# A change to a kernel

A Trainium2 kernel in raw Bass. Each change is traced through the code before it is run; then its result is given, and at the end why.

## The inputs

The reference program's inputs, by name, type and shape:

~~~text
x: float32 [50000, 128]
src: int32 [50000]
dst: int32 [50000]
L0_gnn_coeffs_t: float32 [3]
L0_gnn_lin_weight: float32 [3, 128, 128]
L0_gnn_lin_bias: float32 [3, 128]
L0_gnn_att_src: float32 [3, 1, 4, 32]
L0_gnn_att_dst: float32 [3, 1, 4, 32]
L1_gnn_W1: float32 [256, 128]
L1_gnn_b1: float32 [128]
L1_gnn_W2: float32 [128, 1]
L1_gnn_b2: float32 [1]
L1_gnn_Wl: float32 [128, 128]
L1_gnn_bl: float32 [128]
~~~

## The kernel

This version passes the check below. Parts that the changes do not touch are left out, as marked.

~~~python
import concourse.bass as bass
from concourse import mybir
from contextlib import ExitStack
F32 = mybir.dt.float32
I32 = mybir.dt.int32
ALU = mybir.AluOpType
ACT = mybir.ActivationFunctionType
AX = mybir.AxisListType
P = 128
N = 50000
E = 50000
D = 128
HEADS = 4
CH = D // HEADS
SLICES = 3
EPS = 1e-5
SLOPE = 0.2
BIG = 1e38
EC = 14
T = 2 * EC * -(-E // (P * 2 * EC))
ECHUNKS = T // EC
SLOTS = EC + 1
SRC_BUFS = 4
PAD_DST = P * T - 1
SKIP = 1 << 17
LAST_FULL = (P - 1) * T
REST = E - LAST_FULL
NC = 10
NB = 6
NB_OUT = 10
NCHUNKS = N // (P * NC)
TAIL = N - NCHUNKS * P * NC
NGROUP = 3
NGROUPS = -(-NC // NGROUP)
assert SRC_BUFS == 4 and ECHUNKS % SRC_BUFS == 0 and NGROUPS == 4
assert 0 < T - NCHUNKS * NC <= NGROUP
XT = D + HEADS
XD = D + HEADS
HW = D + 2
# ... lines 40 to 45 stand in the diff
    eng.wait_ge(sem, value)
def wait_apart(eng, past, sem, value):
    wait_past(eng, sem, value)
    if not isinstance(value, int):
        eng.sem_inc(past, 1)
class Chunk:
    def __init__(self, c, buf, turn, parts=P, tiles=NC):
        self.c, self.buf, self.turn, self.parts, self.tiles = c, buf, turn, parts, tiles
    def rows(self, table, cols):
        if self.parts == P:
            part = table[bass.ds(self.c * (P * NC), P * NC), cols]
        else:
            part = table[NCHUNKS * P * NC:N, cols]
        return part.rearrange("(p j) f -> p j f", p=self.parts)
    def group(self, g):
        return self.c * NGROUPS + g, g % 2, g * NGROUP, min(NGROUP, self.tiles - g * NGROUP)
    def groups(self):
        return -(-self.tiles // NGROUP)
def uses(buf, buffers):
    return len(range(buf, NCHUNKS + 1, buffers))
def node_chunks(eng, body, lead, buffers):
    def at(c):
        if 0 <= c < NCHUNKS:
            return Chunk(c, c % buffers, c // buffers)
        return Chunk(c, c % buffers, c // buffers, parts=TAIL, tiles=1) if c == NCHUNKS else None
    turns = (NCHUNKS - lead) // buffers
    for c in range(-lead, buffers):
        body(*(at(c + i) for i in range(lead + 1)))
    with eng.Fori(1, turns) as k:
        for h in range(buffers):
            body(*(Chunk(buffers * k + (h + i), (h + i) % buffers, k + (h + i) // buffers) for i in range(lead + 1)))
    for c in range(buffers * turns, NCHUNKS + 1):
        body(*(at(c + i) for i in range(lead + 1)))
LAG = 3
assert ((NCHUNKS - 2) // NB * NB + 2 - LAG + NB) * NC <= T + 2 * EC
# ... lines 81 to 128 left out
    def sb(self, name, shape, dt=F32):
        return self.ctx.enter_context(self.nc.sbuf_tensor(name, shape, dt))
# ... lines 131 to 137 left out
class Const:
    def __init__(self, m):
        self.ident = m.sb("ident", [P, P])
        self.ones = m.sb("ones", [P, P])
        self.before = m.sb("before", [P, P])
# ... lines 143 to 159 left out
        self.pool_past = m.sem("pool_past")
        self.sp_past = m.sem("sp_past")
        self.trash = m.sb("trash", [P, 1])
# ... lines 163 to 171 left out
class First:
# ... lines 173 to 181 left out
    def pick(self, pool, k, by_src, c, b):
        wait_apart(pool, k.pool_past, self.ready, c + 1)
        for j in range(EC):
            pool.indirect_dma_start(self.rows[b][:, j, :], None, by_src[:, :],
                                    bass.IndirectOffsetOnAxis(self.at[b][:, j:j + 1], 0)).then_inc(self.picked[b], 16)
class Joint:
    W = D + HEADS
    def __init__(self, m):
# ... lines 190 to 194 left out
        self.same = [m.sb(f"j_same{i}", [P, 2, P]) for i in range(2)]
# ... lines 196 to 199 left out
        self.cnt = m.sb("j_cnt", [P, 2])
# ... lines 201 to 203 left out
    def keys(self, v, k, e, link):
# ... lines 205 to 209 left out
        link(v.tensor_tensor(flat[:, 0:1], first, last, op=ALU.is_equal))
        v.tensor_tensor(flat[:, 1:2], flat[:, 0:1], k.trash[:, :], op=ALU.mult)
# ... lines 212 to 215 left out
    def matches(self, v, k, key_rows, link):
        key, flat, cnt, far, edge0 = self.key, self.flat, self.cnt, self.far, self.edge0
        for i in range(2):
            link(v.tensor_scalar(self.same[i][:, :, :], key_rows, key[:, i:i + 1], None, op0=ALU.is_equal))
        for i in range(2):
            v.tensor_scalar(self.pen[i][:, :, :], self.same[i][:, :, :], -1.0, BIG, op0=ALU.add, op1=ALU.mult)
        v.tensor_reduce(cnt[:, 1:2], self.same[1][:, 0, :], AX.X, ALU.max)
        link(v.tensor_tensor(self.scrap[:, :], self.same[0][:, 0, :], k.upto[:, :], op=ALU.mult))
        v.tensor_scalar(edge0[:, :], k.trash[:, :], float(1 - N), float(T), op0=ALU.add, op1=ALU.mult)
        link(v.tensor_reduce(cnt[:, 0:1], self.scrap[:, :], AX.X, ALU.add))
        v.tensor_scalar(flat[:, 3:4], cnt[:, 1:2], -1.0, 1.0, op0=ALU.mult, op1=ALU.add)
        v.tensor_tensor(edge0[:, :], edge0[:, :], self.head_len[:, :], op=ALU.subtract)
        link(v.tensor_scalar(flat[:, 0:1], cnt[:, 0:1], 1.0, None, op0=ALU.is_equal))
        link(v.tensor_tensor(flat[:, 1:2], flat[:, 3:4], flat[:, 2:3], op=ALU.mult))
        for i in range(2):
            ins = v.scalar_tensor_tensor(out=far[:, i:i + 1], in0=key[:, i:i + 1], scalar=-float(SKIP), in1=flat[:, i:i + 1],
                                         op0=ALU.add, op1=ALU.mult)
        link(v.scalar_tensor_tensor(out=edge0[:, :], in0=edge0[:, :], scalar=-float(SKIP), in1=flat[:, 2:3],
                                    op0=ALU.add, op1=ALU.mult))
        for i in range(2):
            v.tensor_scalar(self.put[i][:, :], far[:, i:i + 1], float(SKIP), None, op0=ALU.add)
        link(v.tensor_scalar(self.h_put[:, :], edge0[:, :], float(SKIP), None, op0=ALU.add))
# ... lines 238 to 250 left out
def opening(nc, m, k, e, src, dst, flag, coeffs, lin_weight, lin_bias, att_src, att_dst, w1, b1, w2, b2, wl, bl):
    ahead = m.sb("ahead", [P, 1], I32)
# ... lines 253 to 261 left out
    with nc.Block(no_gpsimd_drain=True) as block:
        @block.sync
        def _(sp):
            wait_apart(sp, k.sp_past, blank, 1)
# ... lines 266 to 269 left out
            with nc.allow_non_contiguous_dma(reason="the last edge of every row, once"):
                sp.dma_start(ahead[1:EVEN + 1, :], rows(dst)[0:EVEN, T - 1:T]).then_inc(dst_in, 16)
                sp.dma_start(ahead[EVEN + 1:P, :], rows(dst)[EVEN:P - 1, T - 1:T]).then_inc(dst_in, 16)
# ... lines 273 to 276 left out
            wait_apart(sp, k.sp_past, src_in, 48)
        @block.scalar
        def _(act):
# ... lines 280 to 297 left out
        def _(pool):
            wait_apart(pool, k.pool_past, k.filled, 1)
            nc.gpsimd.affine_select(out=k.ident[:, :], in_=k.ones[:, :], pattern=[[-1, P]], compare_op=ALU.is_equal,
                                    fill=0.0, base=0, channel_multiplier=1).then_inc(k.drawn, 1)
            nc.gpsimd.affine_select(out=k.before[:, :], in_=k.ones[:, :], pattern=[[1, P]], compare_op=ALU.is_gt,
                                    fill=0.0, base=0, channel_multiplier=-1).then_inc(k.drawn, 1)
            nc.gpsimd.affine_select(out=k.upto[:, :], in_=k.ones[:, :], pattern=[[-1, P]], compare_op=ALU.is_ge,
                                    fill=0.0, base=0, channel_multiplier=1).then_inc(k.drawn, 1)
            nc.gpsimd.iota(k.trash[:, :], pattern=[[0, 1]], base=N, channel_multiplier=1,
                           allow_small_or_imprecise_dtypes=True).then_inc(k.drawn, 1)
            wait_apart(pool, k.pool_past, k.drawn, 4)
        @block.vector
        def _(v):
# ... lines 311 to 313 left out
            v.memset(ahead[0:1, :], 0).then_inc(blank, 1)
            v.memset(k.ones[:, :], 1.0).then_inc(k.filled, 1)
            v.memset(k.eps[:, :], EPS).then_inc(k.filled, 1)
            v.wait_ge(dst_in, 16 * 5)
            v.tensor_copy(ahead_f[:, :], ahead[:, :])
# ... lines 319 to 323 left out
            v.tensor_reduce(fall[:, :], falls[:, :], AX.X, ALU.max).then_inc(step, 1)
# ... lines 325 to 329 left out
        def _(pe):
            pe.wait_ge(step, 3)
            pe.matmul(ps_f[0:1, 0:1], fall[:, :], k.ones[:, 0:1], start=True, stop=True).then_inc(counted, 1)
def edges_sorted(nc, m, k, e, flag, by_low, by_dst):
# ... lines 334 to 351 left out
    with nc.Block(no_gpsimd_drain=True) as block:
        @block.gpsimd
        def _(pool):
            with pool.If(pool.value_load(flag[0:1, 0:1], min_val=0, max_val=P) != 0):
                nc.gpsimd.iota(number_i[:, :], pattern=[[1, RADIX]], base=0, channel_multiplier=0).then_inc(numbered, 1)
                for n, radix, table in passes:
                    with pool.Fori(0, T) as t:
                        wait_apart(pool, k.pool_past, ready, n * T + t + 1)
                        pool.indirect_dma_start(table[:, :], bass.IndirectOffsetOnAxis(at_i[:, 0:1], 0), pair[:, :],
                                                None).then_inc(sent, 16)
                        wait_apart(pool, k.pool_past, sent, 16 * (n * T + t + 1))
                        pool.sem_inc(taken, 1)
        @block.sync
        def _(sp):
            with sp.If(sp.value_load(flag[0:1, 0:1], min_val=0, max_val=P) != 0):
                for n, radix, table in passes:
                    wait_apart(sp, k.sp_past, taken, (n + 1) * T)
                    sp.dma_start(pairs[:, :, :], table.rearrange("(p t) two -> p t two", t=T)).then_inc(back, 16)
                    wait_apart(sp, k.sp_past, back, 16 * (n + 1))
        @block.tensor
        def _(pe):
            with pe.If(pe.value_load(flag[0:1, 0:1], min_val=0, max_val=P) != 0):
                for n, radix, table in passes:
                    pe.wait_ge(counted, n + 1)
                    pe.matmul(ps_c[:, 0:radix], k.ones[:, :], count[:, 0:radix], start=True, stop=True)
# ... lines 377 to 379 left out
        def _(v):
            with v.If(v.value_load(flag[0:1, 0:1], min_val=0, max_val=P) != 0):
# ... lines 382 to 390 left out
                for n, radix, table in passes:
# ... lines 392 to 399 left out
                    with v.Fori(0, T) as t:
                        v.scalar_tensor_tensor(out=count[:, 0:radix], in0=number[:, 0:radix],
                                               scalar=bucket[:, bass.ds(t, 1)], in1=count[:, 0:radix],
                                               op0=ALU.is_equal, op1=ALU.add).then_inc(step, 1)
# ... lines 404 to 413 left out
                    with v.Fori(0, T) as t:
                        v.scalar_tensor_tensor(out=scrap[:, 0:radix], in0=number[:, 0:radix],
                                               scalar=bucket[:, bass.ds(t, 1)], in1=place[:, 0:radix],
                                               op0=ALU.is_equal, op1=ALU.mult, accum_out=at[:, :]).then_inc(step, 1)
                        v.scalar_tensor_tensor(out=place[:, 0:radix], in0=number[:, 0:radix],
                                               scalar=bucket[:, bass.ds(t, 1)], in1=place[:, 0:radix],
                                               op0=ALU.is_equal, op1=ALU.add).then_inc(step, 1)
                        v.wait_ge(step, 2 * t + (base + 2))
                        v.tensor_copy(at_i[:, :], at[:, :])
                        v.tensor_copy(pair[:, :], pairs[:, bass.ds(t, 1), :].rearrange("p one two -> p (one two)")).then_inc(ready, 1)
# ... lines 424 to 430 left out
def k_ones(k, n):
    return k.ones[:, 0:1].to_broadcast([P, n])
def norm_stats(v, x, stats, parts, tiles):
    for j in tiles:
        ins = v.bn_stats(stats[0:parts, j, :], x(j))
# ... lines 436 to 447 left out
def nodes_in(nc, m, k, e, first, joint, x, by_src, by_dst, pairs, spent):
# ... lines 449 to 498 left out
    with nc.Block(no_gpsimd_drain=True) as block:
        @block.sync
        def _(sp):
            def body(now, _1, _2, _3, _4, coming):
                if now and now.node:
                    ch = now.node
                    part = (slice(0, ch.parts), slice(0, ch.tiles))
                    wait_apart(sp, k.sp_past, mul_kept, ch.c * NGROUPS + ch.groups())
                    sp.dma_start(ch.rows(by_src, slice(0, XT)), src_rows[ch.buf][part]).then_inc(src_stored[ch.buf], 16)
                    sp.dma_start(ch.rows(pairs, slice(0, PAIR)), pair_rows[ch.buf][part]).then_inc(stored[ch.buf], 16)
                if now and now.edge:
                    ch = now.edge
                    wait_apart(sp, k.sp_past, e_kept, ch.c + 1)
                    sp.dma_start(by_dst[:, bass.ds(ch.c * NC, columns(ch)), :],
                                 dst_rows[ch.buf][:, 0:columns(ch), :]).then_inc(e_stored[ch.buf], 16)
                if coming and coming.node:
                    ch = coming.node
                    wait_apart(sp, k.sp_past, src_stored[ch.buf], 16 * ch.turn)
                    wait_apart(sp, k.sp_past, stored[ch.buf], 16 * ch.turn)
# ... lines 518 to 521 left out
            for h in range(-(-EC // NC)):
                wait_apart(sp, k.sp_past, e_stored[h], 16)
            sp.dma_start(first.dst[0][:, :, :], by_dst[:, 0:EC, :]).then_inc(first.streamed[0], 16)
            for h in range(NB):
                wait_apart(sp, k.sp_past, stored[h], 16 * uses(h, NB))
                wait_apart(sp, k.sp_past, e_stored[h], 16 * uses(h, NB))
        @block.gpsimd
        def _(pool):
            def body(_0, _1, _2, _3, coming):
                if coming:
                    wait_apart(pool, k.pool_past, indexed, coming.c + 1)
                    wait_apart(pool, k.pool_past, e_stored[coming.buf], 16 * coming.turn)
# ... lines 534 to 538 left out
            for h in range(NB):
                wait_apart(pool, k.pool_past, src_stored[h], 16 * uses(h, NB))
            first.pick(pool, k, by_src, 0, 0)
        @block.vector
        def _(v):
            def weights():
# ... lines 545 to 561 left out
                v.tensor_scalar(bias_wide[:, :], k.ones[:, :], cols[:, 0:1], None, op0=ALU.mult).then_inc(spread, 1)
# ... lines 563 to 567 left out
            def marks():
# ... lines 569 to 580 left out
                v.tensor_scalar(in_head[:, :], e.dst_f[:, :], e.dst_f[:, 0:1], None, op0=ALU.is_equal)
                link(v.tensor_scalar(in_tail[:, :], e.dst_f[:, :], e.dst_f[:, T - 1:T], None, op0=ALU.is_equal))
                v.tensor_scalar(e.reset[:, :], starts[:, :], -BIG, None, op0=ALU.mult)
                v.tensor_scalar(e.go_on_rev[:, ::-1], e.last[:, :], -1.0, 1.0, op0=ALU.mult, op1=ALU.add)
                v.tensor_reduce(joint.head_len[:, :], in_head[:, :], AX.X, ALU.add)
# ... lines 586 to 589 left out
                link(v.scalar_tensor_tensor(out=work[:, :], in0=e.dst_f[:, :], scalar=-float(SKIP), in1=work[:, :],
                                            op0=ALU.add, op1=ALU.mult))
                v.tensor_scalar(e.put[:, :], work[:, :], float(SKIP), None, op0=ALU.add)
                link(v.tensor_scalar(starts[:, :], e.dst_f[:, :], float(N), float(N + P - 1), op0=ALU.is_ge, op1=ALU.mult))
                v.tensor_tensor(e.key_rev[:, 0:T][:, ::-1], starts[:, :], src_f[:, :], op=ALU.max)
                link(v.tensor_scalar(e.pick_rev[:, 0:T][:, ::-1], src_f[:, :], 2.0, 1.0, op0=ALU.mult, op1=ALU.add))
                joint.keys(v, k, e, link)
# ... lines 597 to 651 left out
            def keep(ch, g):
# ... lines 653 to 657 left out
                if g == 0:
                    v.wait_ge(biased, ch.c + 1)
                    v.tensor_copy(pair_rows[ch.buf][0:p, 0:ch.tiles, D:HW],
                                  small[ch.buf][0:p, 6:8, 0:ch.tiles].rearrange("p two j -> p j two"))
# ... lines 662 to 689 left out
            v.tensor_scalar(e.dst_pick[:, 0:T], e.dst_f[:, :], float(N - 1), None, op0=ALU.min).then_inc(limited, 1)
# ... lines 691 to 702 left out
        def _(act):
            def turn(slot, g):
# ... lines 705 to 712 left out
                if edge and g < edge.groups():
                    q, b, _, _ = edge.group(g)
# ... lines 715 to 719 left out
            def norm(slot, g):
                node, edge, s = slot.node, slot.edge, small[slot.buf]
                if node and g < node.groups():
                    p = node.parts
                    q, b, j0, n = node.group(g)
                    for j in range(j0, j0 + n):
# ... lines 726 to 728 left out
                if edge and g < edge.groups():
                    j0, n = edge_group(edge, g)
                    for j in range(j0, j0 + n):
# ... lines 732 to 752 left out
        def _(pe):
# ... lines 754 to 756 left out
            def turn_over(slot, g):
# ... lines 758 to 766 left out
                if edge and g < edge.groups():
                    q, b, _, _ = edge.group(g)
# ... lines 769 to 774 left out
            def multiply(slot, g):
# ... lines 776 to 785 left out
                if edge and g < edge.groups():
                    q, b, _, _ = edge.group(g)
# ... lines 788 to 812 left out
def attention(nc, m, k, e, first, spent, x, by_src, by_dst, pairs, h_rev, sums, joint):
    TG = 4
    tgroups = [(j, min(TG, EC - j)) for j in range(0, EC, TG)]
    NT = len(tgroups)
    assert NT % 2 == 0
# ... lines 818 to 839 left out
    turned = [m.sb(f"at_turned{i}", [P, TG, P]) for i in range(2)]
    blank = m.sb("blank", [P, EC, AGG])
# ... lines 842 to 883 left out
    with nc.Block(no_gpsimd_drain=True) as block:
        @block.gpsimd
        def _(pool):
# ... lines 887 to 890 left out
            def pick(c, b):
                first.pick(pool, k, by_src, c, b)
            def put_rows(c, b):
                for j in range(EC):
                    if j % TG == 0:
                        wait_apart(pool, k.pool_past, rows_done, NT * c + j // TG + 1)
                    pool.indirect_dma_start(pairs[:, :], bass.IndirectOffsetOnAxis(put_at[b][:, j:j + 1], 0),
                                            out_rows[b][:, j, :], None, bounds_check=N - 1,
                                            oob_is_err=False).then_inc(put[b], 16)
            LEAD = SRC_BUFS - 1
            for c in range(1, LEAD):
                pick(c, c)
            with pool.Fori(0, ECHUNKS // SRC_BUFS - 1) as t:
                for h in range(SRC_BUFS):
                    put_rows(SRC_BUFS * t + h, h % 2)
                    pick(SRC_BUFS * t + (h + LEAD), (h + LEAD) % SRC_BUFS)
            for c in range(ECHUNKS - SRC_BUFS, ECHUNKS):
# ... lines 908 to 910 left out
                if c + LEAD < ECHUNKS:
                    pick(c + LEAD, (c + LEAD) % SRC_BUFS)
            wait_apart(pool, k.pool_past, j_ready, 1)
            for i in range(2):
                pool.indirect_dma_start(pairs[:, :], bass.IndirectOffsetOnAxis(joint.put[i][:, 0:1], 0), j_rows[i][:, :], None,
                                        bounds_check=N - 1, oob_is_err=False).then_inc(j_out, 16)
            for b in range(2):
                wait_apart(pool, k.pool_past, h_out[b], 16 * (ECHUNKS // 2))
            pool.indirect_dma_start(h_rev.rearrange("p t f -> (p t) f"), bass.IndirectOffsetOnAxis(joint.h_put[:, 0:1], 0),
                                    j_h[1][:, :], None, bounds_check=P * T - 1, oob_is_err=False).then_inc(j_out, 16)
            for b in range(2):
                wait_apart(pool, k.pool_past, put[b], PUTS * (ECHUNKS // 2))
            wait_apart(pool, k.pool_past, j_out, 48)
        @block.sync
        def _(sp):
            def chunk(c, b, turn, b4, turn4):
                if not (isinstance(c, int) and c < 2):
                    wait_apart(sp, k.sp_past, ready, c + (SRC_BUFS - 1))
# ... lines 929 to 931 left out
                else:
                    wait_apart(sp, k.sp_past, cleared, 1)
                wait_apart(sp, k.sp_past, picked[b4], PICKS * (turn4 + 1))
                sp.dma_start(sums[bass.ds(c * (P * EC), P * EC), :].rearrange("(p j) f -> p (j f)", p=P),
                             blank[:, :, :].rearrange("p j f -> p (j f)")).then_inc(zeroed, 16)
            def store_h(c, b):
                wait_apart(sp, k.sp_past, norm_done, NT * (c + 1))
# ... lines 939 to 943 left out
            sp.dma_start(sums[P * T:P * T + P, :], blank[:, 0, :]).then_inc(zeroed, 16)
            wait_apart(sp, k.sp_past, zeroed, 16 * (ECHUNKS + 1))
            for b in range(2):
                wait_apart(sp, k.sp_past, h_out[b], 16 * (ECHUNKS // 2))
            wait_apart(sp, k.sp_past, j_h_kept, 2)
            sp.dma_start(h_rev[:, 0:1, :].rearrange("p one f -> p (one f)"), j_h[0][:, :]).then_inc(j_tails_out, 16)
            wait_apart(sp, k.sp_past, j_tails_out, 16)
        @block.vector
        def _(v):
# ... lines 953 to 962 left out
            def chunk(c, b, turn, b4, turn4):
# ... lines 964 to 1023 left out
                wait_past(v, norm_done, NT * c)
# ... lines 1025 to 1038 left out
                v.tensor_reduce(caught_sum[:, :], caught[:, :, :], AX.X, ALU.add)
                v.tensor_reduce(few_sum[:, :, :], few[:, :, :, :], AX.X, ALU.add).then_inc(step, 1)
                at(13)
                v.wait_ge(scaled, c + 1)
                v.tensor_copy(out[:, :, D:HW], s[:, 6:8, :].rearrange("p two j -> p j two"))
                head = joint.head
                v.tensor_tensor(head[:, 0:D], head[:, 0:D], caught_sum[:, :], op=ALU.add)
                v.tensor_tensor(head[:, D:D + 2 * HEADS], head[:, D:D + 2 * HEADS],
                                few_sum[:, :, :].rearrange("p two h -> p (two h)"), op=ALU.add).then_inc(step, 1)
                for g, (j, n) in enumerate(tgroups):
                    v.wait_ge(mul_done, NT * c + g + 1)
# ... lines 1050 to 1062 left out
            for i in range(2):
# ... lines 1064 to 1066 left out
                link(v.tensor_reduce(j_top[i][:, :], j_cand[:, :, :], AX.X, ALU.max))
# ... lines 1068 to 1113 left out
        def _(act):
            one = k.ones[:, 0:1].to_broadcast([P, EC])
# ... lines 1116 to 1118 left out
            def chunk(c, b, turn):
# ... lines 1120 to 1130 left out
                wait_past(act, turn_done, NT * (c - 1))
                for j0, n in tgroups:
                    for j in range(j0, j0 + n):
# ... lines 1134 to 1136 left out
                for g, (j, n) in enumerate(tgroups):
                    act.wait_ge(turn_done, NT * c + g + 1)
                    wait_past(act, mul_done, NT * c + g - 1)
# ... lines 1140 to 1151 left out
        def _(pe):
            def chunk(c, b, turn):
                def turn_over(g):
                    j, n = tgroups[g]
                    pe.wait_ge(norm_done, NT * c + g + 1)
                    wait_past(pe, turn_kept, NT * c + g)
# ... lines 1158 to 1161 left out
                for g, (j, n) in enumerate(tgroups):
                    if g + 1 < NT:
                        turn_over(g + 1)
                    pe.wait_ge(turn_kept, NT * c + g + 1)
                    wait_past(pe, rows_done, NT * c + g - 1)
                    for i in range(n):
                        ins = pe.matmul(ps_p[g % 2][:, i * D:(i + 1) * D], turned[g % 2][:, i, :], k.w1_src[:, :], start=True, stop=True)
                    ins.then_inc(mul_done, 1)
            edge_chunks(pe, chunk)
            pe.wait_ge(set_up, 2)
            for hd in range(HEADS):
                for i in range(2):
                    ins = pe.transpose(j_m[:, (2 * hd + i) * P:(2 * hd + i + 1) * P],
                                       j_part[i][:, D + hd:D + hd + 1].to_broadcast([P, P]), k.ident[:, :])
            ins.then_inc(j_peaks, 1)
            pe.wait_ge(j_stage, 2)
            for i in range(2):
                for j in range(2):
                    ins = pe.matmul(j_s[:, i * W:(i + 1) * W], joint.same[j][:, i, :], j_scaled[:, j, :], start=(j == 0), stop=(j == 1))
            ins.then_inc(j_summed, 1)
            pe.wait_ge(turn_kept, NT * ECHUNKS)
            for i in range(2):
                pe.wait_ge(j_h_kept, 2)
                pe.transpose(ps_t[:, i * P:(i + 1) * P], j_h[i][:, :], k.ident[:, :]).then_inc(j_muls, 1)
            pe.wait_ge(j_stage, 5)
            for i in range(2):
                pe.matmul(ps_t[:, 256 + i * D:256 + (i + 1) * D], j_ht[i][:, :], k.w1_src[:, :], start=True, stop=True).then_inc(j_muls, 1)
def messages(nc, m, k, e, ahead, pairs, h_rev, sums):
    TG = 4
    tgroups = [(j, min(TG, EC - j)) for j in range(0, EC, TG)]
    NT = len(tgroups)
    VG = 3
    vgroups = [(j, min(VG, EC - j)) for j in range(0, EC, VG)]
    NV = len(vgroups)
    h_in = [m.sb(f"me_h{i}", [P, EC, D]) for i in range(2)]
    prod = [m.sb(f"me_prod{i}", [P, EC, HW]) for i in range(2)]
    out = [m.sb(f"me_out{i}", [P, EC, AGG]) for i in range(2)]
    at_in = [m.sb(f"me_at{i}", [P, EC], I32) for i in range(2)]
    at_out = [m.sb(f"me_to{i}", [P, EC], I32) for i in range(2)]
    keys = [m.sb(f"me_keys{i}", [P, EC]) for i in range(2)]
    ends = m.sb("me_ends", [P, D, SLOTS])
# ... lines 1203 to 1211 stand in the diff
    less = m.sb("me_less", [P, EC])
    to_f = m.sb("me_to_f", [P, EC])
    logit = m.sb("me_logit", [P, EC])
    msg = m.sb("me_msg", [P, EC, AGG])
    ps_t = m.ps("me_ps_t")
    ps_q = [m.ps(f"me_ps_q{i}") for i in range(2)]
    ps_r = m.ps("me_ps_r")
    ps_v = [m.ps(f"me_ps_v{i}") for i in range(2)]
    held = m.ps("me_held", 2)
    HF = D // 2
    keep = held[:, 0:HF * SLOTS].rearrange("p (f j) -> p f j", f=HF)
    mask = held[:, HF * SLOTS:HF * SLOTS + EC]
    assert HF * SLOTS + EC <= 2 * 512
    landed = m.sems("me_landed", 2)
    picked = m.sems("me_picked", 2)
    added = m.sem("me_added")
    ready, set_up, ends_in, keep_in, scanned = (m.sem("me_indices"), m.sem("me_set_up"), m.sem("me_ends_in"),
                                                m.sem("me_keep_in"), m.sem("me_scanned"))
    turn_done, turn_kept, q_done, q_kept, r_done, r_kept = (m.sem("me_turn_done"), m.sem("me_turn_kept"), m.sem("me_q_done"),
                                                            m.sem("me_q_kept"), m.sem("me_r_done"), m.sem("me_r_kept"))
    step, dotted, masked, msg_done, to_done, v_done, v_kept, free = (
        m.sem("me_step"), m.sem("me_dotted"), m.sem("me_masked"), m.sem("me_msg_done"), m.sem("me_to_done"),
        m.sem("me_v_done"), m.sem("me_v_kept"), m.sem("me_out_free"))
    STEPS = 4 + NT
    halves = pairs.rearrange("n (two f) -> (n two) f", two=2)
    PIECES = 7
    LATE = 8
# ... lines 1239 to 1245 stand in the diff
        with eng.Fori(1, ECHUNKS // 2 - 1) as k:
            body(2 * k, 0, k)
            body(2 * k + 1, 1, k)
        body(ECHUNKS - 2, 0, ECHUNKS // 2 - 1)
        body(ECHUNKS - 1, 1, ECHUNKS // 2 - 1, after=False)
    with nc.Block(no_gpsimd_drain=True) as block:
        @block.gpsimd
        def _(pool):
# ... lines 1254 to 1263 stand in the diff
                if ahead:
                    wait_apart(pool, k.pool_past, ready, c + 3)
# ... lines 1266 to 1276 stand in the diff
                    pick(b, j)
            chunk(0, 0)
            chunk(1, 1)
            with pool.Fori(1, ECHUNKS // 2 - 1) as t:
                chunk(2 * t, 0)
                chunk(2 * t + 1, 1)
            chunk(ECHUNKS - 2, 0, ahead=False)
            chunk(ECHUNKS - 1, 1, ahead=False)
# ... lines 1285 to 1295 stand in the diff
                        ahead.fetch(sp, pairs, fetches[i])
            for c in range(PACE + 1):
                chunk(c, c % 2, paced=False)
            with sp.Fori((PACE + 1) // 2, (ECHUNKS - LATE) // 2) as t:
                chunk(2 * t, 0)
                chunk(2 * t + 1, 1)
            for i in range(LATE):
                c = ECHUNKS - LATE + i
                chunk(c, c % 2, fetches=range(FETCHES * i // LATE, FETCHES * (i + 1) // LATE))
        @block.vector
        def _(v):
            def indices(c, b):
                v.tensor_copy(keys[b][:, :], e.key_rev[:, bass.ds(c * EC, EC)])
                v.tensor_copy(at_in[b][:, :], e.pick_rev[:, bass.ds(c * EC, EC)]).then_inc(ready, 1)
            def match(c, b):
                for g, (j0, n) in enumerate(tgroups):
                    v.wait_ge(r_done, NT * c + g + 1)
                    if g == 0:
                        wait_past(v, v_done, NV * (c - 1))
                    for i in range(n):
# ... lines 1316 to 1336 stand in the diff
            def chunk(c, b, turn, after=True):
                base = c * STEPS
                def at(n):
                    v.wait_ge(step, base + n)
                wait_past(v, scanned, c)
                v.wait_ge(ends_in, c + 1)
                v.tensor_copy(ends[:, :, 0:1], xn[1 - b][:, :, EC:SLOTS]).then_inc(step, 1)
                v.wait_ge(keep_in, c + 1)
                at(1)
                for fs in (slice(0, HF), slice(HF, D)):
                    ins = v.tensor_tensor_scan(xn[b][:, fs, :].rearrange("p f j -> p (f j)"), held[:, 0:HF * SLOTS],
# ... lines 1348 to 1354 stand in the diff
                at(3)
                v.tensor_tensor(to_f[:, :], once[:, :], less[:, :], op=ALU.mult).then_inc(step, 1)
                opening = isinstance(c, int) and c == 0
                if after and not opening:
                    match(c + 1, 1 - b)
                at(4)
                if not (isinstance(c, int) and c < 2):
                    v.wait_ge(added, 16 * EC * (c - 1))
                v.tensor_tensor(at_out[b][:, :], to_f[:, :], spill[:, :], op=ALU.add).then_inc(to_done, 1)
                v.wait_ge(picked[b], 16 * EC * (turn + 1))
                z = prod[b]
                for g, (j, n) in enumerate(tgroups):
                    js = slice(j, j + n)
                    v.wait_ge(q_done, NT * c + g + 1)
                    v.tensor_tensor(z[:, js, 0:D], z[:, js, 0:D], ps_q[g % 2][:, 0:n * D].rearrange("p (j f) -> p j f", j=n),
                                    op=ALU.add).then_inc(q_kept, 1)
                    v.wait_ge(q_kept, NT * c + g + 1)
                    v.scalar_tensor_tensor(out=z[:, js, 0:D], in0=z[:, js, 0:D], scalar=0.0,
                                           in1=k.w2[:, :].unsqueeze(1).to_broadcast([P, n, D]), op0=ALU.max,
                                           op1=ALU.mult).then_inc(step, 1)
                at(4 + NT)
                v.tensor_reduce(logit[:, :], z[:, :, 0:D], AX.X, ALU.add).then_inc(dotted, 1)
                v.wait_ge(dotted, c + 1)
                indices(c + 2, b)
                v.wait_ge(masked, c + 1)
                wait_past(v, v_done, NV * c)
                v.tensor_scalar(msg[:, :, D], mask, 2.0, None, op0=ALU.mult)
                v.tensor_tensor(msg[:, :, 0:D], xn[b][:, :, 1:SLOTS].rearrange("p f j -> p j f"),
                                mask.unsqueeze(2).to_broadcast([P, EC, D]), op=ALU.mult).then_inc(msg_done, 1)
                if opening:
                    match(c + 1, 1 - b)
            chunks_but_last(v, chunk)
        @block.scalar
        def _(act):
            def spread(c, b, turn):
# ... lines 1390 to 1396 left out
            def chunk(c, b, turn, after=True):
                for g, (j, n) in enumerate(tgroups):
                    act.wait_ge(turn_done, NT * c + g + 1)
                    wait_past(act, q_done, NT * c + g - 1)
# ... lines 1401 to 1407 left out
                if not (isinstance(c, int) and c < 2):
                    act.wait_ge(added, 16 * EC * (c - 1))
                for g, (j, n) in enumerate(vgroups):
                    q = NV * c + g
                    act.wait_ge(v_done, q + 1)
                    act.activation(out[b][:, j:j + n, :], ps_v[(NV * b + g) % 2][:, 0:n * AGG].rearrange("p (j f) -> p j f", j=n),
                                   ACT.Copy).then_inc(v_kept, 1)
            chunks_but_last(act, chunk)
        @block.tensor
        def _(pe):
            def rows_of_keys(c, b):
                pe.wait_ge(ready, c + 1)
                for g, (j, n) in enumerate(tgroups):
                    wait_past(pe, r_kept, NT * c + g)
                    for i in range(n):
                        ins = pe.transpose(ps_r[:, i * P:(i + 1) * P], keys[b][:, j + i:j + i + 1].to_broadcast([P, P]),
                                           k.ident[:, :])
                    ins.then_inc(r_done, 1)
            rows_of_keys(0, 0)
            def chunk(c, b, turn, after=True):
                opening = isinstance(c, int) and c == 0
                def turn_over(g):
                    j, n = tgroups[g]
                    wait_past(pe, turn_kept, NT * c + g)
                    for i in range(n):
                        ins = pe.transpose(ps_t[:, i * P:(i + 1) * P], xn[b][:, :, 1 + j + i], k.ident[:, :])
                    ins.then_inc(turn_done, 1)
                pe.wait_ge(scanned, c + 1)
                turn_over(0)
                for g, (j, n) in enumerate(tgroups):
                    if g + 1 < NT:
                        turn_over(g + 1)
                    pe.wait_ge(turn_kept, NT * c + g + 1)
                    wait_past(pe, q_kept, NT * c + g - 1)
                    for i in range(n):
                        ins = pe.matmul(ps_q[g % 2][:, i * D:(i + 1) * D], turned[g % 2][:, i, :], k.w1_dst[:, :], start=True, stop=True)
                    ins.then_inc(q_done, 1)
                    if g == 1 and after and not opening:
                        rows_of_keys(c + 1, 1 - b)
                pe.wait_ge(msg_done, c + 1)
                for g, (j, n) in enumerate(vgroups):
                    q = NV * c + g
# ... lines 1450 to 1459 stand in the diff
            chunks_but_last(pe, chunk)
def nodes_out(nc, m, k, ahead, pairs, sums, out):
    x1, x_in = ahead.x1, ahead.x_in
    total = [m.sb(f"no_total{i}", [P, NC, AGG]) for i in range(NB_OUT)]
    mixed = [m.sb(f"no_mixed{i}", [P, NC, D]) for i in range(NB_OUT)]
    turned = [m.sb(f"no_turned{i}", [P, NGROUP, P]) for i in range(2)]
    small = [m.sb(f"no_small{i}", [P, 6, NC]) for i in range(NB_OUT)]
    ps_t = [m.ps(f"no_ps_t{i}") for i in range(2)]
    ps_y = [m.ps(f"no_ps_y{i}") for i in range(2)]
    sum_in = m.sems("no_sum_landed", NB_OUT)
    stored = m.sems("no_stored", NB_OUT)
    biased, norm_done = m.sem("no_biased"), m.sem("no_norm_done")
    step, mixed_done, turn_done, turn_kept, mul_done, y_done, res_done = (
        m.sem("no_step"), m.sem("no_mixed_done"), m.sem("no_turn_done"), m.sem("no_turn_kept"),
        m.sem("no_mul_done"), m.sem("no_y_done"), m.sem("no_res_done"))
    with nc.Block(no_gpsimd_drain=True) as block:
        @block.sync
        def _(sp):
            def body(now, *ahead):
                coming = ahead[-1]
                if coming:
                    p, n = coming.parts, coming.tiles
                    wait_apart(sp, k.sp_past, stored[coming.buf], 16 * coming.turn)
                    sp.dma_start(total[coming.buf][0:p, 0:n, :], coming.rows(sums, slice(0, AGG))).then_inc(sum_in[coming.buf], 16)
                    if not (isinstance(coming.c, int) and coming.c < NB_OUT):
                        sp.dma_start(x1[coming.buf][0:p, 0:n, :], coming.rows(pairs, slice(0, HW))).then_inc(x_in[coming.buf], 16)
                if now:
                    wait_apart(sp, k.sp_past, res_done, now.c + 1)
                    sp.dma_start(now.rows(out, slice(0, D)), x1[now.buf][0:now.parts, 0:now.tiles, 0:D]).then_inc(stored[now.buf], 16)
            node_chunks(sp, body, lead=NB_OUT - 2, buffers=NB_OUT)
            for h in range(NB_OUT):
                wait_apart(sp, k.sp_past, stored[h], 16 * uses(h, NB_OUT))
        @block.vector
        def _(v):
            def mix(ch, g):
                p, s = ch.parts, small[ch.buf]
                q, b, j0, n = ch.group(g)
                for j in range(j0, j0 + n):
# ... lines 1498 to 1512 left out
            def scales(ch, part):
                p, n, s, a, x = ch.parts, ch.tiles, small[ch.buf], total[ch.buf], x1[ch.buf]
                if part == 0:
# ... lines 1516 to 1518 left out
                    v.scalar_tensor_tensor(out=s[0:p, 4:6, 0:n], in0=a[0:p, 0:n, D + 1].unsqueeze(1).to_broadcast([p, 2, n]),
                                           scalar=0.5, in1=x[0:p, 0:n, D:HW].rearrange("p j two -> p two j"),
# ... lines 1521 to 1537 left out
        def _(act):
# ... lines 1539 to 1545 left out
            def norm(ch, g):
                p, s = ch.parts, small[ch.buf]
                q, b, j0, n = ch.group(g)
                for j in range(j0, j0 + n):
# ... lines 1550 to 1562 left out
            node_chunks(act, body, lead=2, buffers=NB_OUT)
        @block.tensor
        def _(pe):
            def multiply(ch, g):
                p = ch.parts
                q, b, j, n = ch.group(g)
                pe.wait_ge(turn_kept, q + 1)
                wait_past(pe, y_done, q - 1)
                for i in range(n):
                    y = ps_y[b][0:p, i * D:(i + 1) * D]
                    ins = pe.matmul(y, turned[b][:, i, 0:p], k.wl[:, :], start=True, stop=True)
                ins.then_inc(mul_done, 1)
            def turn_over(ch, g):
                p = ch.parts
                q, b, j, n = ch.group(g)
                pe.wait_ge(mixed_done, q + 1)
                wait_past(pe, turn_kept, q - 1)
                for i in range(n):
                    ins = pe.transpose(ps_t[b][:, i * P:i * P + p], mixed[ch.buf][0:p, j + i, :], k.ident[0:p, 0:p])
                ins.then_inc(turn_done, 1)
            def body(now, next_):
                if not now:
                    turn_over(next_, 0)
                    return
                for g in range(now.groups()):
                    if g + 1 < now.groups():
                        turn_over(now, g + 1)
                    elif next_:
                        turn_over(next_, 0)
                    multiply(now, g)
            node_chunks(pe, body, lead=1, buffers=NB_OUT)
def program(nc, x, src, dst, coeffs, lin_weight, lin_bias, att_src, att_dst, w1, b1, w2, b2, wl, bl, out):
    def scratch(name, shape, dt=F32):
        return nc.dram_tensor(name, shape, dt, kind="Internal").ap()
    by_src = scratch("by_src", [N, XT])
# ... lines 1598 to 1604 stand in the diff
        k = Const(shared)
        e = Edges(shared)
        flag = shared.sb("unsorted", [1, 1], I32)
        joint = Joint(shared)
        early, middle_sems = ExitStack(), ExitStack()
        def run(part, *args, sem_ctx=outer):
            with ExitStack() as ctx:
                m = Mem(nc, ctx, sem_ctx)
                part(nc, m, k, *args)
                return m.taken
        spent = run(opening, e, src, dst, flag, coeffs, lin_weight, lin_bias, att_src, att_dst, w1, b1, w2, b2, wl, bl, sem_ctx=early)
        spent += run(edges_sorted, e, flag, by_low, by_key, sem_ctx=early)
        with ExitStack() as middle:
            first = First(Mem(nc, middle, outer))
            spent = run(nodes_in, e, first, joint, x, by_src, by_dst, pairs, spent, sem_ctx=middle_sems)
            early.close()
            run(attention, e, first, spent, x, by_src, by_dst, pairs, h_rev, sums, joint)
        middle_sems.close()
        with ExitStack() as late:
            ahead = Ahead(Mem(nc, late))
            run(messages, e, ahead, pairs, h_rev, sums)
            run(nodes_out, ahead, pairs, sums, out)
_INS = ['x', 'src', 'dst', 'L0_gnn_coeffs_t', 'L0_gnn_lin_weight', 'L0_gnn_lin_bias', 'L0_gnn_att_src', 'L0_gnn_att_dst',
        'L1_gnn_W1', 'L1_gnn_b1', 'L1_gnn_W2', 'L1_gnn_b2', 'L1_gnn_Wl', 'L1_gnn_bl']
def kernel(**inputs):
    import numpy as _np
    import concourse.bacc as _bacc
    from concourse import mybir as _mybir
    from concourse.bass_utils import run_bass_kernel_spmd as _run
    nc = _bacc.Bacc("TRN2", target_bir_lowering=False, num_devices=1)
    arrays, args = {}, []
    for name in _INS:
        a = _np.ascontiguousarray(inputs[name])
        arrays[f"in_{name}_dram"] = a
        args.append(nc.dram_tensor(f"in_{name}_dram", a.shape, _mybir.dt.from_np(a.dtype), kind="ExternalInput").ap())
    out = nc.dram_tensor("out_0_dram", (N, D), _mybir.dt.float32, kind="ExternalOutput").ap()
# ... lines 1641 to 1643 left out
~~~

## The check

Each version is built for the chip and then run in the instruction-level simulator with its race detector on. The run must end, and the outputs must be finite and agree with the reference within bounds. A version can fail by a data race, a semaphore race, a deadlock, NaN or inf, wrong values, a read of memory that it has not written, or a refusal by the build. The simulator fills memory that was never written with NaN and refuses most reads of bytes that still belong to an earlier tile.

## Change 1, to the kernel above

~~~diff
--- before.py
+++ after.py
@@ -40,6 +40,7 @@
 PAIR = 2 * HW
 AGG = D + 2
 RADIX = max(P, T)
+SPILL = 3 * P
 def wait_past(eng, sem, value):
     if isinstance(value, int) and value <= 0:
         return
@@ -1203,9 +1204,13 @@
     xn = [m.sb(f"me_xn{i}", [P, D, SLOTS]) for i in range(2)]
     turned = [m.sb(f"me_turned{i}", [P, TG, P]) for i in range(2)]
     same = [m.sb(f"me_same{i}", [P, EC, P]) for i in range(2)]
-    cross = [m.sb(f"me_cross{i}", [P, EC // 2, P]) for i in range(2)]
-    cnt = [m.sb(f"me_cnt{i}", [P, EC]) for i in range(2)]
-    cross_cnt = [m.sb(f"me_cross_cnt{i}", [P, EC]) for i in range(2)]
+    pair_at = {}
+    for j0, n in tgroups:
+        for i in range(1, n):
+            for a in range(i):
+                pair_at[j0 + a, j0 + i] = len(pair_at)
+    cross = [m.sb(f"me_cross{i}", [P, len(pair_at), P]) for i in range(2)]
+    cnt = [m.sb(f"me_cnt{i}", [P, TG, EC]) for i in range(2)]
     all_cnt = m.sb("me_all_cnt", [P, EC])
     spill = m.sb("me_spill", [P, EC])
     once = m.sb("me_once", [P, EC])
@@ -1239,7 +1244,7 @@
     FETCHES = NB_OUT * Ahead.PIECES
     PACE = 3
     LEAD = 4
-    assert NT % 2 == 0 and TG % 2 == 0 and EC % 2 == 0 and N + 2 * P <= P * T + P
+    assert NT % 2 == 0 and TG % 2 == 0 and EC % 2 == 0 and N + TG * P <= P * T + SPILL
     def chunks_but_last(eng, body):
         body(0, 0, 0)
         body(1, 1, 0)
@@ -1254,10 +1259,10 @@
             def pick(b, j):
                 pool.indirect_dma_start(prod[b][:, j, :], None, halves[:, :],
                                         bass.IndirectOffsetOnAxis(at_in[b][:, j:j + 1], 0)).then_inc(picked[b], 16)
-            def add_two(c, b, j):
-                wait_apart(pool, k.pool_past, v_kept, NV * c + (j + 1) // VG + 1)
+            def add_group(c, b, j, n):
+                wait_apart(pool, k.pool_past, v_kept, NV * c + (j + n - 1) // VG + 1)
                 wait_apart(pool, k.pool_past, added, 16 * (EC * c + j))
-                for i in (j, j + 1):
+                for i in range(j, j + n):
                     pool.indirect_dma_start(sums[:, :], bass.IndirectOffsetOnAxis(at_out[b][:, i:i + 1], 0),
                                             out[b][:, i, :], None, compute_op=ALU.add).then_inc(added, 16)
             def chunk(c, b, ahead=True):
@@ -1266,11 +1271,11 @@
                     pick(b, 0)
                     pick(b, 1)
                 wait_apart(pool, k.pool_past, to_done, c + 1)
-                for j in range(0, EC, 2):
-                    add_two(c, b, j)
-                    if ahead and j + 2 < EC:
-                        pick(b, j + 2)
-                        pick(b, j + 3)
+                for j, n in tgroups:
+                    add_group(c, b, j, n)
+                    if ahead:
+                        for i in range(j + 2, min(j + 2 + n, EC)):
+                            pick(b, i)
             for b in range(2):
                 wait_apart(pool, k.pool_past, ready, b + 1)
                 for j in range(EC):
@@ -1285,11 +1290,13 @@
             wait_apart(pool, k.pool_past, added, 16 * EC * ECHUNKS)
         @block.sync
         def _(sp):
+            def all_out(adds):
+                return max(j - EC * (adds < 0) for j, _ in tgroups if j <= adds % EC)
             def chunk(c, b, paced=True, fetches=()):
                 wait_apart(sp, k.sp_past, ends_in, c - 1)
                 for i in range(PIECES):
                     if paced:
-                        wait_apart(sp, k.sp_past, added, 16 * (EC * (c - PACE) + 2 * i - LEAD))
+                        wait_apart(sp, k.sp_past, added, 16 * (EC * (c - PACE) + all_out(2 * i - LEAD)))
                     js = slice(i * (EC // PIECES), (i + 1) * (EC // PIECES))
                     sp.dma_start(h_in[b][:, js, :], h_rev[:, bass.ds(c * EC + i * (EC // PIECES), EC // PIECES), :]).then_inc(landed[b], 16)
                     if i < len(fetches):
@@ -1316,21 +1323,22 @@
                         j = j0 + i
                         v.scalar_tensor_tensor(out=same[b][:, j, :], in0=ps_r[:, i * P:(i + 1) * P],
                                                scalar=keys[b][:, j:j + 1], in1=k.upto[:, :],
-                                               op0=ALU.is_equal, op1=ALU.mult, accum_out=cnt[b][:, j:j + 1])
-                    for i in range(1, n, 2):
+                                               op0=ALU.is_equal, op1=ALU.mult, accum_out=cnt[b][:, TG - 1, j:j + 1])
+                    for i in range(1, n):
                         j = j0 + i
-                        ins = v.scalar_tensor_tensor(out=cross[b][:, j // 2, :], in0=ps_r[:, (i - 1) * P:i * P],
-                                                     scalar=keys[b][:, j:j + 1], in1=k.ones[:, :],
-                                                     op0=ALU.is_equal, op1=ALU.mult, accum_out=cross_cnt[b][:, j:j + 1])
+                        for a in range(i):
+                            ins = v.scalar_tensor_tensor(out=cross[b][:, pair_at[j0 + a, j], :], in0=ps_r[:, a * P:(a + 1) * P],
+                                                         scalar=keys[b][:, j:j + 1], in1=k.ones[:, :],
+                                                         op0=ALU.is_equal, op1=ALU.mult, accum_out=cnt[b][:, a, j:j + 1])
                     ins.then_inc(r_kept, 1)
             for b in range(2):
                 indices(b, b)
             v.memset(keep[:, :, 0:1], 0.0)
             v.memset(xn[1][:, :, EC:SLOTS], 0.0)
             for b in range(2):
-                v.memset(cross_cnt[b][:, :], 0.0)
+                v.memset(cnt[b][:, :, :], 0.0)
             for j in range(EC):
-                v.tensor_scalar(spill[:, j:j + 1], k.trash[:, :], float(P * (j % 2)), None, op0=ALU.add)
+                v.tensor_scalar(spill[:, j:j + 1], k.trash[:, :], float(P * (j % TG)), None, op0=ALU.add)
             v.memset(msg[:, :, D + 1:AGG], -0.5).then_inc(set_up, 1)
             v.wait_ge(set_up, 1)
             match(0, 0)
@@ -1348,7 +1356,7 @@
                                                ends[:, fs, :].rearrange("p f j -> p (f j)"), 0.0, op0=ALU.mult, op1=ALU.add)
                 ins.then_inc(scanned, 1)
                 v.wait_ge(r_kept, NT * (c + 1))
-                v.tensor_tensor(all_cnt[:, :], cnt[b][:, :], cross_cnt[b][:, :], op=ALU.add)
+                v.tensor_reduce(all_cnt[:, :], cnt[b][:, :, :].rearrange("p a j -> p j a"), AX.X, ALU.add)
                 v.tensor_tensor(less[:, :], keys[b][:, :], spill[:, :], op=ALU.subtract).then_inc(step, 1)
                 at(2)
                 v.tensor_scalar(once[:, :], all_cnt[:, :], 1.0, None, op0=ALU.is_equal).then_inc(step, 1)
@@ -1450,10 +1458,10 @@
                     wait_past(pe, v_kept, q - 1)
                     for i in range(n):
                         into = ps_v[(NV * b + g) % 2][:, i * AGG:(i + 1) * AGG]
-                        two = (j + i) % 2 == 0
-                        ins = pe.matmul(into, same[b][:, j + i, :], msg[:, j + i, :], start=True, stop=not two)
-                        if two:
-                            ins = pe.matmul(into, cross[b][:, (j + i) // 2, :], msg[:, j + i + 1, :], start=False, stop=True)
+                        later = [a for a in range(j + i + 1, EC) if (j + i, a) in pair_at]
+                        ins = pe.matmul(into, same[b][:, j + i, :], msg[:, j + i, :], start=True, stop=not later)
+                        for a in later:
+                            ins = pe.matmul(into, cross[b][:, pair_at[j + i, a], :], msg[:, a, :], start=False, stop=a == later[-1])
                     ins.then_inc(v_done, 1)
                 if opening:
                     rows_of_keys(c + 1, 1 - b)
@@ -1598,7 +1606,7 @@
     by_dst = scratch("by_dst", [P, T, XD])
     pairs = scratch("node_pairs", [N, PAIR])
     h_rev = scratch("h_rev", [P, T, D])
-    sums = scratch("sums", [P * T + P, AGG])
+    sums = scratch("sums", [P * T + SPILL, AGG])
     by_low, by_key = (scratch(name, [P * T, 2], I32) for name in ("edges_by_low", "edges_by_dst"))
     with ExitStack() as outer:
         shared = Mem(nc, outer)
~~~

### Trace

1. The hunks, in order.
- `SPILL = 3 * P` is a new constant, 384.
- `cross` grows to `[P, len(pair_at), P]`. `cnt` becomes `[P, TG, EC]`. `cross_cnt` goes away.
- The assert becomes `N + TG * P <= P * T + SPILL`.
- `add_two` becomes `add_group(c, b, j, n)`, with a changed wait on `v_kept`. The picks are regrouped.
- The pacing on `sp` goes through `all_out`.
- `match` compares every pair in a group and writes `cnt[b][:, a, j]`.
- `cnt` is memset, and `spill` uses `P * (j % TG)`.
- `all_cnt` comes from a `tensor_reduce`.
- The PE adds one cross matmul per later member of the group into `ps_v`.
- DRAM `sums` has `P * T + SPILL` rows.

2. Numbers. T = 28 * ceil(50000 / 3584) = 392, ECHUNKS = 28 and P*T = 50176. `tgroups` is (0,4), (4,4), (8,4), (12,2), so NT = 4. `vgroups` starts at 0, 3, 6, 9, 12, so NV = 5. `pair_at` has 6+6+6+1 = 19 entries. The assert reads 50512 <= 50560 and holds.

3. Space. `cross` goes from 2*7*512 = 7168 to 2*19*512 = 19456 bytes per partition, and the counts go from 224 to 448. The tiles of `Ahead` and `Edges` are not all printed, so no total can be formed. The large printed tiles of `messages` come to about 112 KB of the roughly 208 KiB usable, which gives no sign of a refusal.

4. Can `add_group` read `out` too early? For j = 0, n = 4 it waits for `NV*c + 3//3 + 1` = 5c+2, and tile 3 is in vgroup 1. For j = 4: 7//3+1 = 3, and tile 7 is in vgroup 2. For j = 8: 11//3+1 = 4. For j = 12: 13//3+1 = 5. Each wait covers the group's last tile.

5. Are the picks complete? Tiles 0 and 1 are picked before the loop. j = 0 picks 2..5, j = 4 picks 6..9, j = 8 picks 10..13 and j = 12 picks none. That is 14 per chunk, so `picked[b], 16 * EC * (turn + 1)` is still reached. The `ready, c + 3` wait follows the `dotted` reduction of the old `prod[b]`, so the overwrite is ordered.

6. Could a wait on `added` fall inside a group whose DMAs finish in any order? `add_group` waits for 16*(14c+j) at a group start, so all earlier adds have landed. In `all_out`, 2i-4 gives -4, -2, 0, 2, 4, 6, 8. Python gives -4 % 14 = 10, start 8, result -6. Then -2 gives 12-14 = -2, and the rest give 0, 0, 4, 4, 8. All are group boundaries, so no partial count is waited on. At c = 4, i = 0 the value is 16*8, already a whole number of groups. The waits for `16 * EC * (c - 1)` are chunk boundaries too.

7. Counts. Slot TG-1 = 3 takes the tile's own count, and `a` is at most i-1 = 2, so nothing overwrites it. Entries with a >= i stay zero from `v.memset(cnt[b][:, :, :], 0.0)`, which precedes `set_up` and `match(0, 0)`. Every group has n >= 2, so `ins` in the inner loop is set before `then_inc(r_kept, 1)`. `v.wait_ge(r_kept, NT * (c + 1))` precedes the reduction. Its input is an SBUF view `p j a` of shape [128, 14, 4], reduced over a into [128, 14], legal for the vector engine.

8. The PE. For tile 0, `later` is 1, 2, 3. The first matmul has start, and the last cross one has stop. Tile 3 has no later one and stops at once. Each accumulation closes before the next `start`, so clearing the bank's written bits harms no open group, consistent with the Trainium skill's PSUM page. Columns reach 3*130 = 390, inside a bank. `msg[:, a, :]` with a in a later vgroup is covered by `msg_done`, which follows the whole write of `msg`. Reuse of `cross[b]` is held by `wait_past(v, v_done, NV * (c - 1))`, as for `same`.

9. Addresses. `spill[:, j]` is N + p + 128*(j%4): 50000..50127, 50128..50255, 50256..50383 and 50384..50511. `sums` has 50560 rows, so all are in bounds. Rows are distinct within a group, so spilled adds do not collide.

10. Who has written those rows before the accumulate? In `attention`, each chunk writes `sums[bass.ds(c * (P * EC), P * EC), :]`, which over 28 chunks covers 0..50175. Then `sp.dma_start(sums[P * T:P * T + P, :], blank[:, 0, :])` covers 50176..50303. This line is not in the diff. Could a left-out line clear the rest? The total waited for is `16 * (ECHUNKS + 1)`, exactly those 29 DMAs. So rows 50304..50559 have no writer: the clear still spans P rows while the tensor now has 3P past P*T.

11. Are they touched? j%4 = 2 reaches unwritten rows for p >= 48, and j%4 = 3 for every p. A tile goes there when `once` is 0, that is, when its count differs from 1. The padding forces this: REST = 50000 - 49784 = 216, so partition 127 holds 176 padding edges with key N+P-1 = 50127, first in the reversed order. In chunk 0 the group 0..3 holds four equal keys in partition 127. j = 1, 2, 3 have counts 2, 3, 4, so they spill to 50255, 50383 and 50511. Rows 50383 and 50511 were never cleared.

12. The add uses `compute_op=ALU.add`. The Trainium skill's DMA page says that an accumulating DMA reads its destination and writes it later. The first group of chunk 0 therefore reads NaN-filled, never-written DRAM. `nodes_out` reads rows below N only, so NaN would stay out of the output; the fault is the read itself.

13. Weighing. Synchronisation, counts and PSUM groups close. The uncleared spill rows are met on every schedule, in the first chunk, through the padding alone. The forecast is a failed read of memory never written. NaN noticed on the way is the nearest alternative label, and a pass is possible only if reads of DRAM by accumulates go unchecked.

Verdict before the run: it reads memory that it has not written, or goes out of bounds (chance of passing: 8 in 100).

### Result

The version passed the check.

## Why change 1 passed

A near version failed with a semaphore race:

~~~text
SemaphoreRace: SP (I-9435) waits for semaphore $231 me_added >= 160, which can be met by Pool (I-8827) (incremented it to 16), Pool (I-8830) (incremented it to 32), Pool (I-8833) (incremented it to 48), Pool (I-8836) (incremented it to 64), Pool (I-8853) (incremented it to 80), Pool (I-8856) (incremented it to 96), Pool (I-8859) (incremented it to 112), Pool (I-8862) (incremented it to 128), Pool (I-8879) (incremented it to 144), Pool (I-8882) (incremented it to 160) and also by Pool (I-8827) (incremented it to 16), Pool (I-8830) (incremented it to 32), Pool (I-8833) (incremented it to 48), Pool (I-8836) (incremented it to 64), Pool (I-8853) (incremented it to 80), Pool (I-8856) (incremented [cut]
~~~

From that version to this one:

~~~diff
--- before.py
+++ after.py
@@ -1291,9 +1291,11 @@
         @block.sync
         def _(sp):
+            def all_out(adds):
+                return max(j - EC * (adds < 0) for j, _ in tgroups if j <= adds % EC)
             def chunk(c, b, paced=True, fetches=()):
                 wait_apart(sp, k.sp_past, ends_in, c - 1)
                 for i in range(PIECES):
                     if paced:
-                        wait_apart(sp, k.sp_past, added, 16 * (EC * (c - PACE) + 2 * i - LEAD))
+                        wait_apart(sp, k.sp_past, added, 16 * (EC * (c - PACE) + all_out(2 * i - LEAD)))
                     js = slice(i * (EC // PIECES), (i + 1) * (EC // PIECES))
                     sp.dma_start(h_in[b][:, js, :], h_rev[:, bass.ds(c * EC + i * (EC // PIECES), EC // PIECES), :]).then_inc(landed[b], 16)
~~~

The riskiest place is SP's paced wait on `added`. Pool now issues the adds of a whole group, four or two, between its own waits on `added`. The Trainium skill's DMA page says that DMA engines finish independently, and that several DMAs on one queue start in order but need not complete in order. A wait value inside a group can therefore be met by different sets of increments.

The near version kept `2 * i - LEAD`. At c = 4, i = 0 that is 16*(14 - 4) = 160, the message's value: ten adds, so two of the third group, 8..11, whose other two may be in flight. The message lists ten Pool increments as one way to reach 160 and cuts the other off; an alternative using the other adds of that group is likely.

`all_out` rounds the target down to a group start: -6, -2, 0, 0, 4, 4, 8 for i = 0..6. The first wait becomes 16*8 = 128, all of groups 0 and 4. Pool issues group 8 only after `wait_apart(pool, k.pool_past, added, 16 * (EC * c + j))` with j = 8, so only one set can meet 128.

The rule comes from the message; the DMA page supports it. In the kernel before the change, `add_two` waited after every two adds, so even counts were boundaries.

On a chip. No chip run of this version is shown, and a pass in the simulator leaves that open.

The trace in hindsight. Step 12 went wrong, and step 13 ranked it first. It took the accumulating DMA's read of uncleared `sums` rows as a fault in itself, and the verdict made its refusal nearly certain. The printed lines do support the gap: the visible clear stops at `sums[P * T:P * T + P, :]`, and rows 50383 and 50511 are targets. What was assumed is that the check reports such an accumulate. The passing version has the same printed lines, yet nothing was reported; no message shows the reason, and an unprinted clear with another semaphore is not excluded.

Step 12 also stated why values survive: `Chunk.rows` takes `table[NCHUNKS * P * NC:N, cols]` at the tail, so `nodes_out` reads no row from N on, and an add changes only its own row. That made the spill rows discard space, and should have lowered the certainty.

Step 6 is right and covers the real risk, including -6 and 128.

To carry over. When DMA adds are grouped more widely between completion waits, check that every other wait on their semaphore falls on a group boundary, or that each increment it does not count is ordered after the wait or after the increments it counts. An accumulate into rows that the printed code does not clear, and that no later read uses, is not by itself a certain failure of this check.
